# A change to a kernel

A Trainium2 kernel in Tile. Each change is traced through the code before it is run; then its result is given, and at the end why.

## The inputs

The reference program's inputs, by name, type and shape:

~~~text
x: float32 [16, 1024, 256]
adj: int32 [16, 1024, 1024]
L0_gnn_W: float32 [256, 256]
L0_gnn_a: float32 [4, 128]
L1_gnn_W: float32 [256, 256]
L1_gnn_a_src: float32 [4, 64]
L1_gnn_a_dst: float32 [4, 64]
L2_gnn_W: float32 [4, 256, 64]
L2_gnn_a_src: float32 [4, 5, 64]
L2_gnn_a_dst: float32 [4, 5, 64]
L2_gnn_bias: float32 [4, 64]
L2_gnn_ln_gamma: float32 [4, 64]
L2_gnn_ln_beta: float32 [4, 64]
L3_gnn_W: float32 [256, 256]
L3_gnn_a: float32 [1, 512]
~~~

## The kernel

This version passes the check below. Parts that the changes do not touch are left out, as marked.

~~~python
import math
from contextlib import ExitStack
import concourse.bass as bass
import concourse.tile as tile
from concourse import mybir
from concourse.masks import make_identity
from concourse._compat import with_exitstack
F32 = mybir.dt.float32
BF16 = mybir.dt.bfloat16
I32 = mybir.dt.int32
I16 = mybir.dt.int16
FP8 = mybir.dt.float8e4
# ... lines 13 to 16 left out
AX = mybir.AxisListType
P = 128
# ... lines 19 to 40 left out
):
    nc = tc.nc
    B, N, F = x.shape
    H, T, HO = a_src_2.shape
    NB = N // P
    KC = F // P
    HALF = 512
    NH = N // HALF
    SLOPE = (0.2, 0.2, 0.01, 0.2)
    HEADS = (H, H, H, 1)
    NSRC = (H, H, T * H, 1)
    VW = F + T * H
    const = ctx.enter_context(tc.tile_pool(name="const", bufs=1))
    state = ctx.enter_context(tc.tile_pool(name="state", bufs=1))
    work = ctx.enter_context(tc.tile_pool(name="work", bufs=3))
    small = ctx.enter_context(tc.tile_pool(name="small", bufs=4))
    ps_t = ctx.enter_context(tc.tile_pool(name="ps_t", bufs=2, space=bass.MemoryType.PSUM))
    ps_o = ctx.enter_context(tc.tile_pool(name="ps_o", bufs=2, space=bass.MemoryType.PSUM))
    ps_m = ctx.enter_context(tc.tile_pool(name="ps_m", bufs=2, space=bass.MemoryType.PSUM))
    ident = const.tile([P, P], F32, name="ident")
# ... lines 61 to 67 left out
    def rows(src: bass.AP, offset: int, dims: list, name: str, pool, **kw):
        t = pool.tile([P] + [n for _, n in dims], F32, name=name, **kw)
        nc.sync.dma_start(t, bass.AP(tensor=src.tensor, offset=src.offset + offset, ap=[[0, P]] + dims))
        return t
    wa, wd = [], []
    for layer in range(4):
        wa.append(const.tile([P, KC, F + NSRC[layer]], F32, name=f"wa{layer}"))
        wd.append(const.tile([P, KC, NSRC[layer]], F32, name=f"wd{layer}"))
# ... lines 76 to 82 left out
    with tc.tile_pool(name="prep", bufs=3) as prep:
        w3_in = prep.tile([P, KC, F], F32, name="w3_in")
        nc.sync.dma_start(w3_in, w_3.rearrange("(c p) f -> p c f", p=P))
        for k in range(KC):
            pw = ps_m.tile([P, HALF], F32, name="pm")
# ... lines 88 to 90 left out
        def fold(layer: int, row: bass.AP, to: bass.AP, n: int, k: int):
            prod = prep.tile([P, F], F32, name="prod")
            nc.vector.tensor_mul(prod, wa[layer][:, k, :F], row)
            nc.vector.tensor_reduce(to, prod.rearrange("p (h d) -> p h d", h=n), AX.X, ALU.add)
        for side in range(2):
# ... lines 96 to 98 left out
            for k in range(KC):
                for layer, r, n in ((0, r0, H), (1, r1, H), (3, r3, 1)):
                    to = wd[layer][:, k, :] if side else wa[layer][:, k, F:]
                    fold(layer, r if n == 1 else r.rearrange("p h d -> p (h d)"), to, n, k)
            for t in range(T):
                r2 = rows((a_src_2, a_dst_2)[side], t * HO, [[T * HO, H], [1, HO]], f"a2_{side}_{t}", prep, tag="r2")
                for k in range(KC):
                    to = wd[2][:, k, t * H : (t + 1) * H] if side else wa[2][:, k, F + t * H : F + (t + 1) * H]
# ... lines 107 to 149 left out
    def over_rows(layer: int, col: int, to: bass.AP):
        for s in range(NH):
            pb = ps_m.tile([P, HALF], F32, name="pm")
# ... lines 153 to 161 left out
    def attend(layer: int, logits: list, mx: bass.AP, src, po: bass.AP, heads: list, sums: bass.AP):
# ... lines 163 to 165 left out
        src = zeros[:, :n] if src is None else src
# ... lines 167 to 186 left out
    def attention(layer: int, pool, finish):
# ... lines 188 to 192 left out
        for nb in range(NB):
# ... lines 194 to 202 left out
            sums = small.tile([P, H], F32, name="sums")
# ... lines 204 to 212 left out
    def attention_by_type(pool, finish):
        v = v_all[0]
        for h in range(H):
# ... lines 216 to 218 left out
            for nb in range(NB):
# ... lines 220 to 235 left out
                sums = small.tile([P, H], F32, name="sums")
                attend(2, [lt], mx[:, 0:1], None, po, [h], sums)
                inv = small.tile([P, H], F32, name="inv")
                nc.vector.reciprocal(inv[:, 0:1], sums[:, 0:1])
                d = slice(h * HO, (h + 1) * HO)
# ... lines 241 to 249 left out
    def finish_2(nb: int):
        by_head = lambda ap: ap.rearrange("p (h d) -> p h d", h=H)
        wide = lambda ap: ap.unsqueeze(2).to_broadcast([P, H, HO])
# ... lines 253 to 255 left out
        s = small.tile([P, 4, H], F32, name="s")
        nc.vector.tensor_reduce(s[:, 0, :], by_head(o), AX.X, ALU.add)
        nc.vector.tensor_scalar_mul(s[:, 0, :], s[:, 0, :], 1.0 / HO)
# ... lines 259 to 261 left out
        nc.vector.tensor_reduce(s[:, 1, :], by_head(sq), AX.X, ALU.add)
        nc.vector.tensor_scalar(s[:, 2, :], s[:, 1, :], 1.0 / HO, 1e-6, ALU.mult, ALU.add)
# ... lines 264 to 269 left out
    def graph(b, nxt):
        worst = small.tile([P, 1], F32, name="worst")
        nc.vector.tensor_reduce(worst, off01, AX.X, ALU.max)
        pf = ps_m.tile([P, HALF], F32, name="pm")
        nc.tensor.transpose(pf[0:1, :P], worst, ident)
        far_max = small.tile([1, 1], F32, name="far_max")
        nc.vector.tensor_reduce(far_max, pf[0:1, :P], AX.X, ALU.max)
        typed = small.tile([1, 1], I32, name="typed")
        nc.vector.tensor_scalar(typed, far_max, 0.25 * N + 1.0, None, ALU.is_gt)
# ... lines 279 to 283 left out
        with tc.tile_pool(name="l0", bufs=1) as pool:
            attention(0, pool, finish_0)
        if nxt is not None:
            load_x(nxt)
        with tc.tile_pool(name="l1", bufs=1) as pool:
            attention(1, pool, finish_1)
        with tc.If(has_types > 0) as cmp:
            with tc.tile_pool(name="l2t", bufs=1) as pool:
                attention_by_type(pool, finish_2)
        with cmp.Else():
            with tc.tile_pool(name="l2", bufs=1) as pool:
                attention(2, pool, finish_2)
        for nb in range(NB):
            mask(nb, ALU.is_le)
        if nxt is not None:
# ... lines 299 to 303 left out
        with tc.tile_pool(name="l3", bufs=1) as pool:
# ... lines 305 to 310 left out
LEAST = 2.0**-40
LIVE = 4
# ... lines 313 to 318 left out
FETCH = 15000.0
APART = 5000.0
X_APART = 2000.0
LANDS = 8000.0
BY_DVE = 2
ROW_LEAD = 3
STAGGER = 4
V_ONES = 2
# ... lines 327 to 333 stand in the diff
LOADED = 8
ROWS = 1
ATTS = 3
YS = 2
MANY = 4
PACE = 0.0
AHEAD = 52
TURNS = 2
# ... lines 342 to 348 left out
MARGIN = {"PE": M_PE, "ACT": M_ACT, "DVE": M_DVE}
# ... lines 350 to 353 left out
ORDER = (
# ... lines 355 to 361 left out
LATER = 30
LAST = 0
SPREAD = 0
SOONER = 300.0
AT_ONCE = -(10**6)
ACT_STATS = (0,)
SETTLE = 83.0
SECOND = 4000.0
# ... lines 370 to 381 stand in the diff
        self.free = dict.fromkeys(("PE", "ACT", "DVE", "POOL", "SP"), 0.0)
        self.now = 0.0
        self.mode = None
        self.last = None
        self.made = {}
    def spend(self, engine: str, busy: float, more: float = 0.0, reads=(), writes=()):
        start = self.free[engine] if engine == self.last else max(self.free[engine], self.now)
        start = max(start, *(self.made.get(name, 0.0) for name in reads), 0.0)
        self.last = engine
        self.free[engine] = start + busy
        self.now = start + busy + more
        for name in writes:
            self.made[name] = self.now
    def cost(self, engine: str, op: str, a: tuple, k: dict):
        size = lambda ap: math.prod(ap.shape[1:])
        aps = [v for v in (*a, *k.values()) if hasattr(v, "shape")]
        n = max(size(v) for v in aps)
        if engine == "PE":
# ... lines 400 to 408 left out
        if op == "dma_start":
            total = math.prod(a[0].shape) * mybir.dt.size(a[0].dtype)
            return (600.0 if engine == "POOL" else 400.0), 2200.0 + total / 180.0
        given = sum(size(v) == 1 for v in aps)
        if engine == "ACT":
            if "accum_out" in k:
                return 328.0 + 0.833 * n + 92.0 * (given - 1), ACT_LATE + 30.0
            if n == 1024:
                return 1000.0, ACT_LATE
            if n <= 64:
                return 100.0 + 0.7 * n + (0.0, 50.0, 187.0)[min(given, 2)], ACT_LATE
            return 50.0 + 0.833 * n + 114.0 * given + (40.0 if given == 2 else 0.0), ACT_LATE
        if engine == "DVE":
# ... lines 422 to 425 left out
            if op == "scalar_tensor_tensor" and n == 512 and not given:
                return 716.0, DVE_LATE
            if op == "scalar_tensor_tensor" and n > 64 or n > 64:
                return 73.0 + 1.042 * n + 52.0 * given, DVE_LATE
# ... lines 430 to 437 left out
    def engine(self, eng, name: str):
        plan = self
        class Timed:
            def __getattr__(self, op):
                call = getattr(eng, op)
                def timed(*a, **k):
                    r = call(*a, **k)
                    aps = [v.tensor.name for v in (*a, *k.values()) if hasattr(v, "shape")]
                    own = [n for n in aps if not n.startswith(LARGE)]
                    plan.spend(name, *plan.cost(name, op, a, k), own[aps[0] in own :], own[: aps[0] in own])
# ... lines 448 to 451 left out
def kernel_body(ctx: ExitStack, tc: tile.TileContext, *args: bass.AP):
    nc = tc.nc
    keep = ctx.enter_context(tc.tile_pool(name="keep", bufs=1))
    wrong = keep.tile([1, 1], I32, name="wrong")
    fast_path(tc, keep, wrong, *args)
    again = nc.values_load(wrong[0:1, 0:1], min_val=0, max_val=1)
# ... lines 458 to 460 left out
def fast_path(
# ... lines 462 to 464 left out
    wrong: bass.AP,
    x: bass.AP,
    adj: bass.AP,
    w_0: bass.AP,
    a_0: bass.AP,
# ... lines 470 to 481 left out
):
    nc = tc.nc
    ctx.enter_context(tc.manual_schedule())
    plan = Plan()
    pe, act, dve, pool, sp = (
        plan.engine(e, name)
        for e, name in (
            (nc.tensor, "PE"),
# ... lines 490 to 492 left out
            (nc.sync, "SP"),
        )
    )
    G, N, F = x.shape
    H, T, HO = a_src_2.shape
    NB = N // P
    KC = F // P
    QUAD = 4
    NQ2 = NB // 2
    SLOPE = (0.2, 0.2, 0.01, 0.2)
    HEADS = (H, H, H, 1)
    LAYERS = len(HEADS)
    WIDTH = [F // n + 2 for n in HEADS]
    VW = max(n * w for n, w in zip(HEADS, WIDTH))
    MAXN = max(HEADS)
    const = ctx.enter_context(tc.tile_pool(name="const", bufs=1))
    ident = const.tile([P, P], F32, name="ident")
    make_identity(nc, ident)
# ... lines 511 to 518 left out
    greatest = const.tile([P, G * LAYERS], F32, name="greatest")
    sums = const.tile([P, G * NB], F32, name="sums")
    def rows(src: bass.AP, offset: int, dims: list):
        return bass.AP(tensor=src.tensor, offset=src.offset + offset, ap=[[0, P]] + dims)
    wa = [const.tile([P, KC, HEADS[i], WIDTH[i]], F32, name=f"wa{i}") for i in range(LAYERS)]
# ... lines 524 to 527 left out
    work = ctx.enter_context(tc.tile_pool(name="work", bufs=2))
    small = ctx.enter_context(tc.tile_pool(name="small", bufs=4))
# ... lines 530 to 534 left out
    def keep_warm(count: int):
        for _ in range(count):
            nc.tensor.transpose(scratch[:, :P], ident, ident)
    keep_warm(WARM)
    class Graph:
        pass
    class Unit:
        pass
    banks = [0.0] * BANKS
    spare = []
    def free_banks():
        if not spare and at_tile[0] == len(tiles) and not covered and opened and all(opened):
            spare.append(0)
            banks.extend(opened[-2:])
        mine = [k for k in range(BANKS) if banks[k] is not None]
        if spare and banks[BANKS + spare[0] % 2] is not None:
            mine.append(BANKS + spare[0] % 2)
        return mine
    def free_bank():
        mine = free_banks()
        return max(1.0, min(banks[k] for k in mine)) if mine else False
    def bank():
        k = min(free_banks(), key=lambda k: banks[k])
        banks[k] = None
        if k >= BANKS:
            spare[0] += 1
            return ps_o.tile([P, 512], F32, name="po"), k
        return ps_p.tile([P, 512], F32, name=f"pp{k}"), k
    def drop(k: int):
        banks[k] = plan.now
    def free_for(u: "Unit"):
        return free_bank() or (u is main[0] and free_wide())
    def bank_for(u: "Unit"):
        if free_bank() and (u is not main[0] or not free_wide() or free_bank() <= free_wide()):
            t, k = bank()
            return t, lambda: drop(k)
        t, k = wide_bank()
        return t[:, :512], lambda: leave_wide(k)
    wide_free = [0.0, 0.0]
    def free_wide():
        return max(1.0, min((t for t in wide_free if t is not None), default=0.0)) if any(t is not None for t in wide_free) else False
    def wide_bank(dt=F32):
        k = wide_free.index(min(t for t in wide_free if t is not None))
        wide_free[k] = None
        return ps_r.tile([P, 4096 // mybir.dt.size(dt)], dt, name=f"r{k}"), k
    def leave_wide(k: int):
# ... lines 581 to 636 stand in the diff
            or g.b == 1
            and layers[0][0].g.here
# ... lines 639 to 644 stand in the diff
        for k in range(pieces):
            c, q = k * 2 // pieces, k % (pieces // 2)
            some = slice(q * NB // pieces, (q + 1) * NB // pieces)
            of = x[g.b].rearrange("(q p c) f -> c p q f", p=P, c=2)[c][:, some]
            if k and g.b > 1:
                apart = plan.free["SP"] + X_APART
                yield "SP", lambda: apart
            sp.dma_start(g.x[:, c * NQ2 + some.start : c * NQ2 + some.stop, :], of)
        g.here = plan.now
    def load_edges(g: "Graph"):
        old = layers[g.b - LIVE][-1] if g.b >= LIVE else None
        yield "POOL", lambda: (
# ... lines 657 to 663 stand in the diff
        if g.b:
            near = dram.tile([N, N // 2], BF16, name="near", bufs=2)
            to = near.bitcast(FP8)
# ... lines 667 to 675 stand in the diff
                g.at.append(plan.now + 1000.0)
            g.loaded = g.at[0]
            add(g.until + 2 * STEPS, looked_over(g), g.at[-1] + LOOK)
            add(g.until + 2 * STEPS, settled(g), g.at[-1] + LOOK)
            return
        pieces = pieces_of(g)
        for k in range(0, N, N // pieces):
            yield "POOL", lambda: g.cast
            pool.dma_start(to[k : k + N // pieces, :], adj[g.b, k : k + N // pieces, :])
            g.cast = plan.free["POOL"] + (APART if g.b > 1 else APART_1)
        there = plan.now + (FETCH if g.b <= 1 else LANDS)
        for q in range(NQ2):
            yield "SP", lambda: there
            sp.dma_start(g.edges[:, q, :], near[:, q * P : (q + 1) * P], transpose=True)
        g.loaded = plan.now + 3000.0
        g.at = [g.loaded] * NQ2
        add(g.until + 2 * STEPS, looked_over(g), plan.now)
        add(g.until + 2 * STEPS, settled(g), plan.now)
    def settled(g: "Graph"):
        yield "POOL", lambda: max(g.loaded, 1.0)
        nc.gpsimd.drain()
        plan.spend("POOL", SETTLE * pieces_of(g))
    def pieces_of(g: "Graph"):
        return NB if g.b > 1 else 4
    def looked_over(g: "Graph"):
        e = g.edges.bitcast(FP8)
        for k in range(2 * NQ2):
            yield "ACT", lambda: max(g.loaded, 1.0)
            seen = work.tile([P, N], FP8, name="seen", bufs=1)
            at = g.b * NB + k
            of = e[:, k // 2, (k % 2) * N : (k % 2 + 1) * N]
            act.activation(seen, of, AF.Square, bias=-0.5, accum_out=sums[:, at : at + 1], saturate=False)
        g.checked = True
    def mask(g: "Graph", j: int):
        e = g.edges[:, j % NQ2, :].bitcast(FP8)
        return e.rearrange("p (n r c) -> p r n c", r=2, c=2)[:, :, :, j // NQ2]
# ... lines 712 to 714 left out
    def free_for_all(u: "Unit", count: int):
        if count == 1:
            return free_for(u)
        mine = sorted(banks[k] for k in free_banks())
        return len(mine) >= count and max(1.0, mine[count - 1])
    def normal(es: list, rs: bass.AP):
        u = es[0].u
        for e in es:
            e.hn = []
            for i in range(2):
                at = nb = 2 * e.pair + i
                e.hn.append(work.tile([P, F], F32, name="hn", bufs=2 * TURNS))
                (dve if i and (u is main[0] or either()[1] == "DVE") else pool).tensor_scalar(
                    e.hn[-1], u.g.x[:, nb, :], rs[:, 0, at : at + 1], rs[:, 2, at : at + 1], ALU.add, ALU.mult
                )
# ... lines 730 to 736 stand in the diff
        for e in es:
            ph, e.leave = bank_for(u)
            e.ph = ph.rearrange("p (k i n) -> p k i n", k=KC, i=2)
            for i in range(2):
                for k in range(KC):
                    pe.transpose(e.ph[:, k, i, :], e.hn[i][:, k * P : (k + 1) * P], ident)
            e.turned = plan.now
        for e in es:
            yield "ACT", None, AT_ONCE
            e.hT = work.tile([P, KC, 2 * P], F32, name="hT", bufs=PAIRS)
            act.activation(e.hT, e.ph.rearrange("p k i n -> p k (i n)"), AF.Relu)
            e.leave()
            for i in range(2):
                add(u.until, project(e, i), plan.now)
# ... lines 751 to 757 stand in the diff
                at = i * P + c
                pe.matmul(
                    pv[c : c + P // 2, :width],
                    e.hT[:, k, at : at + P // 2],
                    wa[u.layer][:, k, :, :].rearrange("p h e -> p (h e)"),
                    start=(k == 0),
                    stop=(k == KC - 1),
                )
        e.left -= 1
        e.read = plan.now
        yield "ACT", None, AT_ONCE
        act.copy(u.v[:, 2 * e.pair + i, :width], pv[:, :width])
        left()
        u.left -= 1
        u.there = plan.now
# ... lines 773 to 784 left out
    def prepare(u: "Unit"):
        n, w, layer = u.n, u.w, u.layer
        slope = SLOPE[layer]
        width = n * (w + 2)
        by_act = layer in ACT_STATS and u.g.b >= BY_ACT and (layer < 3 or u.g.b < G - 2)
        yield "ACT" if by_act else "DVE", lambda: (
            (u.held is None or u.held.v_done)
            and u.g.here
            and (u.past is None or len(u.past.finished) == u.past.n)
            and max(u.g.here, *(u.past.finished.values() if u.past else (0.0,)))
        )
        if n > 1 or u.g.b >= G - 2:
# ... lines 797 to 800 left out
        plan.now = max(plan.now, u.g.here)
        xt = u.g.x
        st = small.tile([P, NB, 2, 3], F32, name="st", bufs=2)
        rs = small.tile([P, 3, NB], F32, name="rs", bufs=4)
        if by_act:
            for i in range(2 * NB):
                if i == NB:
                    yield "POOL", None
# ... lines 809 to 811 left out
                seen = work.tile([P, N], FP8, name="seen", bufs=1)[:, : 2 * F].bitcast(BF16)
# ... lines 813 to 818 left out
                    act.activation(seen, xt[:, b, :], AF.Identity, accum_out=st[:, b, 0, 0:1])
            yield "POOL", None
            pool.tensor_scalar(rs[:, 1, :], st[:, :, 1, 0], 1.0 / F, 1e-5, ALU.mult, ALU.add)
            pool.tensor_tensor(rs[:, 2, :], rs[:, 1, :], neg_half, ALU.pow)
        else:
            for i in range(NB):
                if i:
                    yield "DVE", None
                dve.bn_stats(st[:, i].rearrange("p c s -> p (c s)"), xt[:, i, :])
# ... lines 828 to 833 stand in the diff
                all(e.turned for e in pairs[-TURNS : len(pairs) - TURNS + count])
                and max([1.0] + [e.turned for e in pairs[-TURNS : len(pairs) - TURNS + count]])
            )
            es = []
            for k in range(count):
                e = Unit()
                e.u, e.pair, e.turned, e.left, e.at = u, pair + k, False, 2, len(pairs)
                pairs.append(e)
                es.append(e)
            g = normal(es, rs)
            add(u.until, g, 0.0, next(g))
        yield "DVE", lambda: not u.left and u.there
# ... lines 846 to 853 left out
        dve.tensor_reduce(mx, v[:, :, :, w : w + 2].rearrange("p b h c -> p c h b"), AX.X, ALU.max)
        if u is main[0]:
            keep_warm(WARM_MAX)
        yield "PE", free_bank
        pm, k = bank()
        turned(pm, mine[:, 1, :])
        yield "DVE", None, AT_ONCE
        top = small.tile([P, 1], F32, name="top", bufs=3)
        dve.tensor_reduce(top, pm[:, : P // 2], AX.X, ALU.max)
        drop(k)
        yield "ACT", None
        act.activation(
            diag[:, : 4 * n].rearrange("p (f c) -> p f c", f=2),
            ident.rearrange("p (f c) -> p f c", f=2)[:, :, : 2 * n],
# ... lines 868 to 870 left out
        yield "PE", free_bank, u.until
        if u is main[0]:
            keep_warm(WARM_TOP)
        pa, k = bank()
        for half in range(0, P, P // 2):
            pe.matmul(pa[half : half + P // 2, : 4 * n], ones, diag[:, : 4 * n])
        yield "DVE", None, AT_ONCE
        c = small.tile([P, 4, MAXN], F32, name="c", bufs=2)
        S, D, U, L = (c[:, i, :n] for i in range(4))
        dve.tensor_reduce(c[:, 0:2, :n], pa[:, : 4 * n].rearrange("p (f c h) -> p c h f", f=2, c=2), AX.X, ALU.max)
        drop(k)
        wide = lambda ap: ap.unsqueeze(2).to_broadcast([P, n, NB])
        arg = small.tile([P, 5, MAXN, NB], F32, name="arg", bufs=2)[:, :, :n, :]
        eng, name = (dve, "DVE") if u is main[0] else either()
        yield name, None, u.until
        eng.tensor_sub(arg[:, 0], s, wide(S))
        u.fac = small.tile([P, 2, n, NB], F32, name=f"fac{n}", bufs=3)
        def others():
            eng, name = (dve, "DVE") if u is main[0] else either()
# ... lines 890 to 902 left out
            yield "POOL", None
            add(u.until, flatten(u, v), plan.now)
        add(u.until, others(), plan.now)
        yield "ACT", None, u.until
        near_end = mine[:, 0, : n * NB].rearrange("p (h b) -> p h b", h=n)
        act.activation(near_end, arg[:, 0], AF.Exp, scale=1.0 - slope)
        u.inv = small.tile([P, n, NB], F32, name=f"inv{n}", bufs=3)
        direct = u is main[0] or n == 1 and u.g.b >= G - DIRECT
        if direct:
            emptied = lambda: n > 1 or u.before is None or len(u.before.ps) == u.before.many * NB
# ... lines 913 to 925 stand in the diff
                add(u.until + LATE, last_layer(u), plan.now)
                return
            else:
                yield "DVE", None, AT_ONCE
                over = units.tile([P, N], F32, name="rows_one", bufs=1)
                dve.tensor_copy(over, pr)
                leave_wide(k)
                u.row.append((over, plan.now))
                add(u.until + LATE, last_layer(u), plan.now)
                return
        yield "PE", free_bank, u.until
        pr, k = bank()
        turned(pr, mine[:, 0, :])
        yield "DVE", None, AT_ONCE
        row = small.tile([P, P // 2], F32, name="row", bufs=1)
        dve.tensor_copy(row, pr[:, : P // 2])
        drop(k)
        yield "SP", None, u.until
        line = dram.tile([MAXN * NB, P], F32, name="line")
        for half in range(0, P, P // 2):
            sp.dma_start(line[: n * NB, half : half + P // 2], row[half : half + n * NB])
        flat = line[: n * NB]
        for h in range(len(u.row), n):
            yield "SP", lambda: (u.before is None or len(u.before.ps) == u.before.many * NB) if n == 1 else taken(ROWS, 4 * u.turn + h)
            if n > 1:
                over = units.tile([P, N], F32, name="rows", bufs=ROWS)
            else:
                over = units.tile([P, N], F32, name="rows_one", bufs=1)
            sp.dma_start(over, bass.AP(tensor=flat.tensor, offset=flat.offset + h * N, ap=[[0, P], [1, N]]))
            u.row.append((over, plan.now))
        if n == 1:
            add(u.until + LATE, last_layer(u), plan.now)
    def turned(to, of):
        for half in range(0, P, P // 2):
            pe.matmul(to[half : half + P // 2, : P // 2], of, ident[:, half : half + P // 2])
    def taken(count: int, k: int):
        k -= count
        return k < 0 or main[k // H].weighed > k % H
    def with_bias(u: "Unit", v: bass.AP):
        yield "POOL", lambda: not flats or (flats[-1].gathered == 2 * H and flats[-1].last)
        flats.append(u)
        u.vals = units.tile([P, NB, VW], F32, name="v_flat", bufs=1)
        to = u.vals.rearrange("p b (h e) -> p b h e", h=u.n)
        bias = bias_r.rearrange("p (h e) -> p h e", h=u.n)
        for b in range(0, NB, 2):
            if b:
                yield "POOL", None
            pool.tensor_add(
                to[:, b : b + 2, :, : u.w],
                v[:, b : b + 2, :, : u.w],
                bias.unsqueeze(1).to_broadcast([P, 2, u.n, u.w]),
            )
        u.biased = plan.now
    def flatten(u: "Unit", v: bass.AP):
        to = v
        if u.layer == 2:
            yield "POOL", lambda: hasattr(u, "biased") and u.biased
            to = u.vals.rearrange("p b (h e) -> p b h e", h=u.n)
        flat = u.fac[:, 1].rearrange("p h b -> p b h")
        for b in range(0, NB, 2):
            eng, name = either()
            yield name, None
            eng.tensor_mul(
                to[:, b : b + 2, :, : u.w],
                to[:, b : b + 2, :, : u.w],
                flat[:, b : b + 2].unsqueeze(3).to_broadcast([P, 2, u.n, u.w]),
            )
        pool.tensor_copy(to[:, :, :, u.w], flat)
        u.flat = plan.now
    half_n = N // 2
# ... lines 996 to 998 left out
    def room():
        return min((t for t in p_free if t is not None), default=None)
    def numerators():
        k = p_free.index(room())
        p_free[k] = None
        p_holds[k] = 2
        return probs.tile([P, N], F32, name=f"p{k}"), k
    def leave(k: int, holds: int = 1):
        p_holds[k] -= holds
        if not p_holds[k]:
            p_free[k] = plan.now
    rowed = [0]
    flats = []
    def row_due():
        if rowed[0] == len(main) * H or rowed[0] * NB - at_tile[0] > ROW_LEAD or not free_wide():
# ... lines 1014 to 1021 left out
        u.across[h] = r, k, plan.now
        u.weighed += 1
    def cover(u: "Unit", h: int, j: int):
        r, at, _ = u.across[h]
# ... lines 1026 to 1071 left out
    def gather():
        u, i, h, j, p, slot, _ = covered.pop(reach()[1])
# ... lines 1074 to 1079 left out
        at = h * (w + 2)
        for q in range(QUAD):
            for c in range(0, P, P // 2):
                pe.matmul(
                    po[c : c + P // 2, q, :],
                    p[:, q * P + c : q * P + c + P // 2],
                    u.vals[:, j, at : at + w + 1],
# ... lines 1087 to 1090 left out
        leave(slot)
        g[1] += 1
        if g[1] == NB:
            u.gathered, u.last = u.gathered + 1, plan.now
            u.v_done = u.v_done or u.shared and u.gathered == 2 * H
# ... lines 1096 to 1098 left out
    room_for_y = lambda: len(ys) < YS or (ys[-YS] is not None and max(1.0, ys[-YS]))
    taking = {}
    def evacuate(u: "Unit", i: int, h: int, po, turn: int):
        w = u.w
        q = slice(i * QUAD, (i + 1) * QUAD)
        yield "ACT" if u.shared else "DVE", lambda: finishing[0] < ATTS or (u, h) in taking
# ... lines 1105 to 1108 left out
        if u.shared:
            act.copy(att[:, q, :], po)
# ... lines 1111 to 1121 left out
    def either():
        idle = at_tile[0] == len(tiles) and plan.free["DVE"] <= plan.free["POOL"] + SOONER
        return (dve, "DVE") if idle else (pool, "POOL")
    def finish(u: "Unit", h: int, att, total):
        n, w = u.n, u.w
        at = h * (w + 2)
        wide = lambda ap: ap.unsqueeze(2).to_broadcast([P, NB, w])
        row = lambda ap: ap[:, h * w : (h + 1) * w].unsqueeze(1).to_broadcast([P, NB, w])
        xs = u.g.x[:, :, h * w : (h + 1) * w]
        eng, name = either()
        if u.shared:
            yield "DVE", None
# ... lines 1134 to 1139 left out
        if u.layer == 2:
            eng.tensor_add(att, att, u.v[:, :, at : at + w])
            u.added += 1
            u.v_done = u.added == n
            yield "DVE", None
            s = small.tile([P, 4, NB], F32, name="s", bufs=ATTS)
            st = small.tile([P, NB, 2, 3], F32, name="st64", bufs=ATTS)
# ... lines 1147 to 1151 left out
            if name == "DVE":
                yield "DVE", None
# ... lines 1154 to 1163 left out
                yield name, None
            eng.tensor_mul(att, att, row(gamma_r))
            eng.tensor_add(att, att, row(beta_r))
        eng.tensor_add(xs, att, xs)
        finishing[0] -= 1
        u.finished[h] = plan.now
        if len(u.finished) == n:
            u.spent = True
            yield "DVE", None
# ... lines 1173 to 1178 stand in the diff
            and hasattr(u, "flat")
            and at_tile[0] >= u.gate
            and not row_due()
            and (late[0] < LATE_TILES or (at_tile[0] == len(tiles) and room() is not None and late[0] < TILES - 1))
        )
        free = lambda: due() and free_wide() and max(u.g.loaded, u.ready, free_wide())
        soon = lambda: u.ready and at_tile[0] == len(tiles) and room() and late[0] < TILES - 1 and max(u.ready, room())
        begun = at_tile[0]
        part = N // u.many
        for i in range(u.many):
            if i == 1:
                add(u.until + LATE_SUMS, last_sums(u), plan.now)
            for j in range(0, NB, u.many):
                if u.kept:
                    yield "DVE", soon
                    late[0] += 1
                    cover_late(u, i, j, u.kept[0][:, i * part : (i + 1) * part])
                    continue
                yield "ACT", free, begun + LATE + int((i * NB + j) * SPREAD)
                late[0] += 1
                r, at = wide_bank()
                act.copy(r[:, :part], u.row[0][0][:, i * part : (i + 1) * part])
                yield "DVE", room, at_tile[0]
                cover_late(u, i, j, r[:, :part])
                leave_wide(at)
        if u.kept:
            leave_wide(u.kept[1])
    def last_sums(u: "Unit"):
        w = u.w
        begun = at_tile[0]
        half = NB // u.many
        def adds(po, nb: int, j: int):
            tile_of, slot, there = u.ps[nb // half * NB + j]
            q = nb % half
            plan.now = max(plan.now, there)
# ... lines 1214 to 1221 left out
            if q == half - 1:
                late[0] -= j % u.many == u.many - 1
                leave(slot)
        def result(po, nb: int):
# ... lines 1226 to 1228 left out
            ys.append(None)
            dve.scalar_tensor_tensor(y, po[:, :w], inv, u.g.x[:, nb, :], ALU.mult, ALU.add)
            return y
        last = u is layers[-1][-1]
        def leaves(po, k, nb: int):
            yield "DVE", room_for_y
# ... lines 1235 to 1237 left out
            else:
# ... lines 1239 to 1242 left out
                ys.append(None)
                yield "ACT", None
                act.activation(y, po[:, :w], AF.Copy, scale=inv)
            drop(k)
            if not last:
                eng, name = either()
                yield name, None
                eng.tensor_add(y, y, u.g.x[:, nb, :])
            made = plan.now + (0.0 if last else STORE)
            yield "SP", lambda: made
            sp.dma_start(rows_of(out[u.g.b])[nb // NQ2, nb % NQ2], y)
            ys[mine] = plan.now
            u.out += 1
            if u.out == NB:
# ... lines 1257 to 1262 stand in the diff
        if last:
            yield "PE", lambda: there(0) and free_bank() and len(banks) > BANKS and all(t is not None for t in banks) and max(there(0), *banks)
            free = [bank() for _ in range(4)]
            for j in range(NB):
                if j:
                    yield "PE", lambda: there(j)
                for nb in range(half):
                    adds(free[nb][0], nb, j)
            for nb in range(half):
                add(-(10**6), leaves(free[nb][0], free[nb][1], nb), plan.now)
            first = half
        for nb in range(first, NB):
            for j in range(NB):
                t = nb // half * NB + j
                yield "PE", lambda: there(t) and (j or free_bank()) and max(there(t), 0.0 if j else free_bank()), begun + int((nb * NB + j) * PACE) + LATE_SUMS
                if j == 0:
                    po, k = bank()
# ... lines 1280 to 1289 stand in the diff
            u = Unit()
            u.g, u.layer, u.n, u.w = g, layer, HEADS[layer], F // HEADS[layer]
            u.finished, u.row, u.weighed, u.spent, u.left = {}, [], 0, False, NB
            u.ps, u.out = [], 0
            u.many = 2 if b == G - 1 else MANY
            u.across, u.gathered, u.v_done, u.added = {}, 0, False, 0
            u.gate, u.kept = 0, None
            u.shared, u.ready = layer < 2, 0.0
            layers[b].append(u)
    main = [layers[b][k] for b, k in ORDER]
    assert G == len(ORDER) // 3 and len(set(ORDER)) == len(ORDER)
    STEPS = H * NB
    turn = {(u.g.b, u.layer): k * STEPS for k, u in enumerate(main)}
    turn_of = {u: k for k, u in enumerate(main)}
    begins = []
    for b, us in enumerate(layers):
        us[0].g.until = turn[b, 0] - LOADED
        begins.append((turn[b, 0] - EARLY, load(us[0].g), us[0].g.until))
        begins.append((turn[b, 0] - EARLY_EDGES, load_edges(us[0].g), us[0].g.until))
        for k, u in enumerate(us):
            u.past = us[k - 1] if k else None
            if u.n > 1:
                at = turn[b, k] // STEPS
                u.turn = at
                u.held = main[at - 3] if at >= 3 else None
                u.until = turn[b, k]
                begins.append((turn[b, k] - AHEAD, prepare(u), u.until))
            else:
                u.held = layers[b - V_ONES][k] if b >= V_ONES else None
                u.before = layers[b - 1][k] if b else None
                if b >= G - 2:
                    u.held = main[b - G - 1] if len(main) > 2 else None
                if b == G - 3:
                    u.gate = len(main) * STEPS - HOLD
                u.until = turn[b, 2] + 2 * STEPS + STEPS // 2 if b < G - 1 else -(10**5)
# ... lines 1325 to 1330 stand in the diff
        jobs.append([until, ready, *(first or next(gen))[:2], gen])
    first = sorted(range(NB), key=lambda j: (j % NQ2, j))
    tiles = [(u, h, j) for u in main for h in range(H) for j in (first if u is main[0] else range(NB))]
    while True:
        while begins and (begins[0][0] <= at_tile[0] or not jobs):
            _, gen, until = begins.pop(0)
            add(until, gen, 0.0)
        can = []
        def offer(engine, ready, until, what):
            can.append((max(plan.free[engine], ready), until, engine, what))
        if row_due():
            offer("ACT", row_due(), at_tile[0], "row")
        if at_tile[0] < len(tiles) and room() is not None:
            u, h, j = tiles[at_tile[0]]
            if h in u.across and u.g.loaded and u.ready:
                offer("DVE", max(u.across[h][-1], u.g.at[j % NQ2], u.ready, room()), at_tile[0] + SLACK, "cover")
        first = reach()
        if first:
            offer("PE", first[0], at_tile[0] + SLACK, "gather")
        for job in jobs:
            ready = job[3] is None or job[3]()
# ... lines 1352 to 1355 left out
        if not can:
            assert not jobs and not begins and at_tile[0] == len(tiles), "nothing can go on"
            break
        best = {}
        for e in ("SP", "POOL", "DVE", "ACT", "PE"):
# ... lines 1361 to 1365 left out
        plan.now, plan.last = when, None
        if what == "row":
# ... lines 1368 to 1370 left out
            at_tile[0] += 1
        elif what == "gather":
            gather()
        else:
            step = next(what[4], None)
            if step is None:
                jobs.remove(what)
            else:
# ... lines 1379 to 1395 stand in the diff
    "L0_gnn_W",
    "L0_gnn_a",
    "L1_gnn_W",
    "L1_gnn_a_src",
    "L1_gnn_a_dst",
    "L2_gnn_W",
    "L2_gnn_a_src",
    "L2_gnn_a_dst",
# ... lines 1404 to 1409 left out
def build(shapes):
    import concourse.bacc as bacc
    nc = bacc.Bacc("TRN2", target_bir_lowering=False, num_devices=1)
    args = [
        nc.dram_tensor(f"in_{n}_dram", s, mybir.dt.from_np(t), kind="ExternalInput").ap() for n, s, t in shapes
    ]
    args.append(nc.dram_tensor("out_0_dram", shapes[0][1], F32, kind="ExternalOutput").ap())
# ... lines 1417 to 1426 left out
~~~

## The check

Each version is built for the chip and then run in the instruction-level simulator with its race detector on. The run must end, and the outputs must be finite and agree with the reference within bounds. A version can fail by a data race, a semaphore race, a deadlock, NaN or inf, wrong values, a read of memory that it has not written, or a refusal by the build. The simulator fills memory that was never written with NaN and refuses most reads of bytes that still belong to an earlier tile. Tile gives a tile its slot at its first write; tiles of one tag take their slots in the order in which the code first writes them, while other ready work may be reordered; a deadlock over slots is found when the kernel is built. The race detector takes semaphore waits and drains, with what follows from them, as order. Queue order serves between TensorE's matmuls and transposes, except in the row-tile case below; on another engine it does not order a compute instruction's write after an earlier compute instruction's read, whatever the distance. It also counts as data races, when nothing orders them, two engines on one PSUM bank and 32-partition quadrant, reads included; two matmuls from different row tiles of one tiling mode into one bank and quadrant; and two Pool instructions in which different Q7 cores both read or both write the same 16 partitions, the cores being counted from each operand's start partition. A wait on an engine's compute instruction covers its earlier compute instructions. Most reads of SBUF or PSUM bytes last written under another tensor's name are refused, padding included.

## Change 1, to the kernel above

~~~diff
--- before.py
+++ after.py
@@ -327,7 +327,7 @@
 STORE = 2000.0
 HOLD = 100
 DIRECT = 3
-FOLD = 25000.0
+FOLD = 15000.0
 DELAY = 12000.0
 EARLY = 100
 EARLY_EDGES = 110
@@ -370,12 +370,13 @@
 APART_1 = 2000.0
 BLOCK = 5000.0
 LOOK = 25000.0
-WARM = 66
+WARM = 36
 WARM_MAX = 4
-WARM_TOP = 5
-WARM_ROW = 6
+WARM_TOP = 4
+WARM_ROW = 5
 BY_ACT = 2
-FOLD_POOL = (1, 2, 3)
+DIRECT_HEADS = 2
+WARM_FOLD = 20
 LARGE = ("v_", "x_cur", "mask", "sums", "near", "greatest", "p0", "p1", "p2", "p3", "p4", "p5", "p6", "p7", "p8", "p9", "r_", "po", "pl", "pp", "row", "hT", "raw", "inv")
 class Plan:
     def __init__(self):
@@ -581,56 +582,78 @@
         wide_free[k] = plan.now
     folded = {}
     def weights(layer: int):
-        yield "SP", lambda: layers[0][0].g.x is not None and (DELAY * layer + 1.0)
+        own = layers[0][0]
+        yield "SP", lambda: own.g.x is not None and (
+            layer == 0 or (layer < 2 or layer - 2 in folded) and own.row and len(own.row) > DIRECT_HEADS and own.row[DIRECT_HEADS][1] + DELAY * (layer - 1) + 1.0
+        )
         p, slot = numerators()
         n = HEADS[layer]
         w = F // n
-        a = p[:, : 2 * F].rearrange("p (c h e) -> p c h e", c=2, h=n)
-        prod = p[:, 2 * F : 3 * F].rearrange("p (h e) -> p h e", h=n)
-        vectors = (
-            [(a_0, c * HO, [[2 * HO, H], [1, HO]]) for c in range(2)],
-            [(e, 0, [[HO, H], [1, HO]]) for e in (a_src_1, a_dst_1)],
-            [(e, 0, [[T * HO, H], [1, HO]]) for e in (a_src_2, a_dst_2)],
-            [(a_3, c * F, [[F, 1], [1, F]]) for c in range(2)],
-        )[layer]
+        given, turned_w = (p[:, i * KC * F : (i + 1) * KC * F].rearrange("p (c f) -> p c f", c=KC) for i in range(2))
+        edge = small.tile([P, 32], F32, name=f"edge{layer % 2}", bufs=1)
+        dve.memset(edge, 0.0)
         if n == 1:
-            there, other = numerators()
-            there = there[:, : KC * F].rearrange("p (c f) -> p c f", c=KC)
-            sp.dma_start(there, w_3.rearrange("(c p) f -> p c f", p=P))
-        for k in range(KC):
-            f = slice(k * P, (k + 1) * P)
-            if n > 1:
-                of = (
-                    w_2[:, f, :].rearrange("h p e -> p h e")
-                    if layer == 2
-                    else (w_0, w_1)[layer][f, :].rearrange("p (h e) -> p h e", h=H)
+            turned_w = given
+        if layer == 2:
+            for k in range(KC):
+                sp.dma_start(
+                    given[:, k].rearrange("p (h e) -> p h e", h=H),
+                    w_2[:, k * P : (k + 1) * P, :].rearrange("h p e -> p h e"),
                 )
-                sp.dma_start(wa[layer][:, k, :, :w], of)
-        for c in range(2):
-            sp.dma_start(a[:, c], rows(*vectors[c]))
+        else:
+            sp.dma_start(given, (w_0, w_1, None, w_3)[layer].rearrange("(c p) f -> p c f", p=P))
+        part = lambda src, offset, dims: bass.AP(tensor=src.tensor, offset=src.offset + offset, ap=dims)
+        if n == 1:
+            of_edge = edge[:, : 2 * KC].rearrange("p (k c) -> p k c", k=KC)
+            for c in range(2):
+                sp.dma_start(of_edge[:, :, c], part(a_3, c * F, [[1, P], [P, KC]]))
+        else:
+            of_edge = edge[:, : KC * 2 * n].rearrange("p (k c) -> p k c", k=KC)
+            for i in range(2):
+                to = edge[i * HO : (i + 1) * HO, 2 * i : 2 * i + 24].rearrange("p (k z) -> p k z", z=12)
+                for c in range(2):
+                    src, offset, apart = (
+                        (a_0, i * 2 * HO + c * HO, 2 * HO),
+                        ((a_src_1, a_dst_1)[c], i * HO, HO),
+                        ((a_src_2, a_dst_2)[c], i * T * HO, T * HO),
+                    )[layer]
+                    sp.dma_start(to[:, :, c], part(src, offset, [[1, HO], [2 * apart, KC]]))
         if layer == 2:
             for t, e in ((bias_r, bias_2), (gamma_r, gamma_2), (beta_r, beta_2)):
                 sp.dma_start(t, rows(e, 0, [[1, F]]))
         landed = plan.now + (FOLD if layer else 4000.0)
+        yield "PE", lambda: free_bank() and max(landed, free_bank())
+        pw, at = bank()
+        for k in range(KC):
+            for c in range(KC):
+                to = c * KC + k
+                pe.transpose(pw[:, to * P : (to + 1) * P], given[:, k, c * P : (c + 1) * P], ident)
+        yield "ACT", None, AT_ONCE
         if n == 1:
-            for k in range(KC):
-                yield "PE", lambda: free_bank() and max(landed, free_bank())
-                pw, at = bank()
+            act.copy(wa[layer][:, :, 0, :F], pw.rearrange("p (k f) -> p k f", k=KC))
+        else:
+            act.copy(turned_w, pw.rearrange("p (c f) -> p c f", c=KC))
+            act.copy(wa[layer][:, :, :, :w], given.rearrange("p k (h e) -> p k h e", h=n))
+        drop(at)
+        yield "PE", free_bank, AT_ONCE + 1
+        pa, at = bank()
+        for k in range(KC):
+            for half in range(0, P, P // 2):
                 for c in range(KC):
-                    pe.transpose(pw[:, c * P : (c + 1) * P], there[:, c, k * P : (k + 1) * P], ident)
-                yield "DVE", None, AT_ONCE
-                dve.tensor_copy(wa[layer][:, k, 0, :F], pw[:, :F])
-                drop(at)
-            leave(other, 2)
-        for c in range(2):
-            for k in range(KC):
-                name = "POOL" if layer in FOLD_POOL else "DVE"
-                yield name, lambda: landed
-                (pool if layer in FOLD_POOL else dve).tensor_mul(prod, wa[layer][:, k, :, :w], a[:, c])
-                yield "DVE", None
-                dve.tensor_reduce(wa[layer][:, k, :, w + c], prod, AX.X, ALU.add)
+                    pe.matmul(
+                        pa[half : half + P // 2, k * 2 * n : (k + 1) * 2 * n],
+                        turned_w[:, c, k * P + half : k * P + half + P // 2],
+                        of_edge[:, c],
+                        start=(c == 0),
+                        stop=(c == KC - 1),
+                    )
+        yield "ACT", None, AT_ONCE
+        act.copy(wa[layer][:, :, :, w : w + 2], pa[:, : KC * 2 * n].rearrange("p (k h c) -> p k h c", k=KC, h=n))
+        drop(at)
         leave(slot, 2)
         folded[layer] = plan.now
+        if not layer:
+            keep_warm(WARM_FOLD)
     def load(g: "Graph"):
         yield "SP", lambda: (g.b < LIVE or layers[g.b - LIVE][0].g.done) and (
             g.b == 0
@@ -639,6 +662,7 @@
             and layers[0][0].g.here + SECOND
             or g.b > 1
             and layers[g.b - 1][0].g.here
+            and len(layers[0][0].row) > DIRECT_HEADS
         )
         g.x = graphs.tile([P, NB, F], F32, name="x_cur")
         pieces = NB if g.b > 1 else 2
@@ -657,7 +681,8 @@
             (old is None or len(old.ps) == old.many * NB and old.g.checked)
             and (g.b == 0 or layers[g.b - 1][0].g.loaded)
             and (g.b > 1 or g.here)
-            and max(1.0, plan.now if old is None else old.ps[-1][2])
+            and (g.b != 1 or len(layers[0][0].g.at) == NQ2)
+            and max([1.0] + ([layers[g.b - 1][0].g.loaded or 0.0] if g.b else []) + (layers[0][0].g.at if g.b == 1 else []) + ([] if old is None else [old.ps[-1][2]]))
         )
         g.cast = 1.0
         g.edges = graphs.tile([P, NQ2, N], BF16, name="mask")
@@ -667,9 +692,12 @@
         if g.b == 0:
             pool.tensor_copy(sums[:, 0:1], g.x[:, NB - 1, 0:1])
             blocks = [dram.tile([N, P], BF16, name=f"block{q}", bufs=1) for q in range(NQ2)]
+            begun = plan.now
             for q in range(NQ2):
+                if q == NQ2 // 2:
+                    yield "POOL", lambda: g.centred and max(1.0, g.centred)
                 pool.dma_start(blocks[q].bitcast(FP8), adj[0, :, q * 2 * P : (q + 1) * 2 * P])
-            there = [plan.now + BLOCK * (q + 1) for q in range(NQ2)]
+            there = [begun + BLOCK * (q + 1) for q in range(NQ2)]
             for q in range(NQ2):
                 yield "SP", lambda: there[q]
                 sp.dma_start(g.edges[:, q, :], blocks[q], transpose=True)
@@ -730,7 +758,8 @@
         made = plan.now + HN_LATE
         before = [pairs[e.at - PAIRS] for e in es if e.at >= PAIRS]
         yield "PE", lambda: (
-            free_for_all(u, len(es))
+            (u is main[0] or rowed[0])
+            and free_for_all(u, len(es))
             and not any(e.left for e in before)
             and max(made, free_for_all(u, len(es)), *(e.read for e in before))
         )
@@ -751,7 +780,7 @@
     def project(e, i: int):
         u = e.u
         width = u.n * (u.w + 2)
-        yield "PE", lambda: u.layer in folded and free_for(u) and max(folded[u.layer], free_for(u))
+        yield "PE", lambda: u.layer in folded and (u is main[0] or rowed[0]) and free_for(u) and max(folded[u.layer], free_for(u))
         pv, left = bank_for(u)
         for k in range(KC):
             for c in range(0, P, P // 2):
@@ -828,6 +857,7 @@
             eng, name = (dve, "DVE") if u is main[0] else either()
             yield name, None
             merged(st, rs, F, 1e-5, eng)
+            u.g.centred = plan.now
         count = 1 if u is main[0] or n == 1 and u.g.b == G - 1 else JOINED
         for pair in range(0, NB // 2, count):
             yield "POOL", lambda: (
@@ -913,13 +943,16 @@
             yield "PE", lambda: emptied() and free_wide(), u.until
             if u is main[0]:
                 keep_warm(WARM_ROW)
-            pr, k = wide_bank()
-            for b in range(NB):
-                pe.matmul(pr[:, b * P : (b + 1) * P], near_end[:, 0, b : b + 1].to_broadcast([P, P]), ident)
+            for h in range(DIRECT_HEADS if n > 1 else 1):
+                pr, k = wide_bank()
+                for b in range(NB):
+                    pe.matmul(pr[:, b * P : (b + 1) * P], near_end[:, h, b : b + 1].to_broadcast([P, P]), ident)
+                if n > 1:
+                    u.row.append((None, plan.now))
+                    u.across[h] = pr, k, plan.now
+                    rowed[0] = u.weighed = h + 1
             if n > 1:
-                u.row.append((None, plan.now))
-                u.across[0] = pr, k, plan.now
-                rowed[0] = u.weighed = 1
+                pass
             elif at_tile[0] == len(tiles):
                 u.kept = pr, k
                 u.row.append((None, plan.now))
@@ -1173,6 +1206,7 @@
             at = u.g.b * LAYERS + u.layer
             inv = u.inv.rearrange("p h b -> p (h b)")
             dve.tensor_reduce(greatest[:, at : at + 1], inv, AX.X, ALU.add)
+            summed.append(plan.now)
     def last_layer(u: "Unit"):
         due = lambda: (
             u.ready
@@ -1257,6 +1291,7 @@
                 yield "DVE", None
                 at = u.g.b * LAYERS + u.layer
                 dve.tensor_reduce(greatest[:, at : at + 1], u.inv[:, 0, :], AX.X, ALU.add)
+                summed.append(plan.now)
                 u.spent = u.g.done = True
         there = lambda t: len(u.ps) > t and u.ps[t][2]
         first = 0
@@ -1280,10 +1315,22 @@
                 adds(po, nb, j)
             add(-(10**6), leaves(po, k, nb), plan.now)
         u.v_done = True
+    bad = small.tile([P, 4], F32, name="bad", bufs=1)
+    summed = []
+    def others_right():
+        yield "DVE", lambda: len(summed) == G * LAYERS - 1 and all(us[0].g.checked for us in layers) and max(summed)
+        few = greatest[:, : G * LAYERS - 1]
+        dve.tensor_scalar(few, few, 1.0 / LEAST, None, ALU.is_le)
+        dve.tensor_reduce(bad[:, 0:1], few, AX.X, ALU.min)
+        yield "DVE", None
+        dve.tensor_scalar(sums, sums, N / 4.0, None, ALU.not_equal)
+        dve.tensor_reduce(bad[:, 1:2], sums, AX.X, ALU.max)
+        dve.tensor_tensor(bad[:, 3:4], bad[:, 1:2], bad[:, 0:1], ALU.is_ge)
+        dve.tensor_scalar(bad[:, 3:4], bad[:, 3:4], 1.0, None, ALU.add)
     layers = []
     for b in range(G):
         g = Graph()
-        g.here, g.x, g.at = 0.0, None, []
+        g.here, g.x, g.at, g.centred = 0.0, None, [], 0.0
         g.b, g.loaded, g.done, g.left, g.checked = b, False, False, NB, False
         layers.append([])
         for layer in range(LAYERS):
@@ -1325,6 +1372,7 @@
                 begins.append((turn[b, 2] + STEPS // 2, prepare(u), u.until))
     for layer in range(LAYERS):
         begins.append((-(10**6), weights(layer), turn[0, min(layer, 2)] + (layer > 2) * STEPS - 5 * STEPS // 4))
+    begins.append((len(main) * STEPS, others_right(), 10**6))
     begins.sort(key=lambda e: e[0])
     jobs = []
     def add(until, gen, ready, first=None):
@@ -1379,17 +1427,10 @@
                 wait = 0.0 if step[0] == engine else MARGIN.get(step[0], 40.0) if at_tile[0] < len(tiles) else 40.0
                 what[0] = step[2] if len(step) > 2 else what[0]
                 what[1:4] = [(when if step[0] == engine else plan.now) + wait, *step[:2]]
-    bad = small.tile([P, 4], F32, name="bad", bufs=1)
-    nc.vector.tensor_scalar(greatest, greatest, 1.0 / LEAST, None, ALU.is_le)
-    nc.vector.tensor_reduce(bad[:, 0:1], greatest, AX.X, ALU.min)
-    nc.vector.tensor_scalar(bad[:, 0:1], bad[:, 0:1], 1.0, None, ALU.not_equal)
-    nc.vector.tensor_scalar(sums, sums, N / 4.0, None, ALU.not_equal)
-    nc.vector.tensor_reduce(bad[:, 1:2], sums, AX.X, ALU.max)
-    nc.vector.tensor_tensor(bad[:, 2:3], bad[:, 0:1], bad[:, 1:2], ALU.max)
+    nc.vector.tensor_scalar(bad[:, 2:3], greatest[:, G * LAYERS - 1 :], 1.0 / LEAST, bad[:, 3:4], ALU.is_le, ALU.is_lt)
     pb = ps_p.tile([P, 512], F32, name="pp0")
     nc.tensor.transpose(pb[0:1, :P], bad[:, 2:3], ident)
-    nc.vector.tensor_reduce(bad[0:1, 3:4], pb[0:1, :P], AX.X, ALU.max)
-    nc.vector.tensor_copy(wrong, bad[0:1, 3:4])
+    nc.vector.tensor_reduce(wrong, pb[0:1, :P], AX.X, ALU.max)
 _INS = [
     "x",
     "adj",
~~~

### Trace

1. Hunks in order.
   - Constants: `FOLD`, `WARM`, `WARM_TOP` and `WARM_ROW` shrink; `DIRECT_HEADS = 2` and `WARM_FOLD` are new; `FOLD_POOL` goes.
   - `weights`: one p slot is cut into `given` and `turned_w`. New `edge0`/`edge1` tiles appear in `small`. Two PSUM banks are used in turn, and the edge columns come from matmuls.
   - `load` and `load_edges`: new gates, `g.centred`, and the edge DMAs of graph 0 split in two halves.
   - `normal` and `project`: PE gates on `rowed[0]`.
   - `prepare`: sets `centred` and takes two wide banks for heads 0 and 1.
   - `summed`, `others_right`: most of the final check moves earlier, and `bad` moves with it.
   - Tail: one `tensor_scalar` with a pointer operand, and a reduce straight into `wrong`.

2. Sizes. `z=12` and the 64-row halves fit F = 256, HO = 64, H = 4, KC = 2. The slot `p` is [128, 1024] fp32 when N = 1024. `given` takes columns 0:512 and `turned_w` 512:1024, so both fit exactly.

3. Are the edge columns placed right? `of_edge` views columns 0:16 as (k=2, c=8). Head h = 2k+i belongs to feature chunk k at rows i*64 to i*64+63, so its column is 8k + 2(2k+i) + c = 12k + 2i + c. The view `edge[i*HO:(i+1)*HO, 2*i : 2*i+24]` with z = 12 gives just that. First: k=0, i=0 gives 0 and 1. Last: k=1, i=1 gives 14 and 15. The upper slice bound is 26, below 32. The source steps `[2 * apart, KC]` from `i*...`, reaching head 2k+i. For `a_0` apart is 2*HO and c adds HO, agreeing with the old `[2*HO, H]` vectors; layer 2 uses T*HO, as before. Unfilled entries are zero from `dve.memset(edge, 0.0)`, traced before the DMAs, so Tile orders that overlap. No unwritten byte enters the matmul.

4. For n = 1, `edge[:, :4]` holds (k, c), and `[[1, P], [P, KC]]` puts a_3[c*F + 128k + p] there. `of_edge[:, c]` is then two columns, matching 2n = 2.

5. Transposes: `to = c*KC + k` runs over 0, 2, 1, 3, covering 512 columns, one bank. `pw[p, c, 128k+q] = given[q, k, 128c+p]`. For n > 1 that puts output features on partitions and input features along the free dimension. The matmul contracts output features, and `turned_w[:, c, k*P+half : +64]` yields 64 input rows of chunk k. For n = 1 the old code made wa[k][p, 128c+q] = w3[128c+q, 128k+p]; the new copy gives wa[c][p, 128k+q] = w3[128k+q, 128c+p], the same array. There `turned_w = given` has w_3 rows on partitions, so the contraction over rows equals the old sum along wa's free dimension.

6. Could the accumulation groups in `pa` damage each other? Per k and half the order is c=0 with start, then c=1 with stop, closed before the next start. The Trainium skill's PSUM page says the clear removes bits, not data, so finished columns of k=0 survive k=1's start. Every matmul uses all 128 rows; only column tiles differ. The final copy reads "(k h c)" = 2*4*2 = 16 columns, all written.

7. Tag reuse: `edge0` serves layers 0 and 2. Layer 2 requires `layer - 2 in folded`, set after the matmuls that read it. Layers 1 and 3 pair likewise.

8. Do the gates of `weights` form a cycle? Layer 1 waits for `own.row` longer than 2. Graph 0's layer 0 needs only `folded[0]`, whose gate is `g.x is not None`. Two direct entries are appended, then the SP loop starts at h = 2 with `taken(1, 2)`, i.e. k=1 and main[0].weighed 2 > 1. The row arrives; no cycle. h = 3 needs weighed > 2, met by the row step for head 2.

9. `numerators()` is called with no test of `room()`. If every slot were held, `p_free.index(None)` would take a used slot. Layers 1 to 3 now start after row 2, while covers also take slots. Layer 3 formerly took two slots and now takes one. Covers and gathers run in balance on lines partly left out, and the number of slots is unseen too. The printed lines do not show exhaustion, though this stays open as a build deadlock.

10. Two wide banks behind one test: the yield checks only one `free_wide()`, yet `wide_bank()` runs twice. Who could hold the other? `bank_for` gives wide banks only to `main[0]`, and `not u.left` passes only after every `left()`; `e.leave()` precedes each projection. `row_due` has no first row to serve yet and layer 3 is far off. Both are free. `near_end[:, h, ...]` for h = 1 is written, since the Exp covers n heads. `rowed[0]` becomes 2, so the next row step looks at entry 2, which holds a real tile, and it waits until at_tile is 13, when head 0's bank can have been left after 8 tiles. For n = 1 the range is 1, and `pr, k` survive the loop.

11. Gate `rowed[0]` on other units' turns: could a foreign pair block main[0]? main[0]'s pair p needs pair p-2 turned; a foreign untouched pair inserted between would stick. Graph 1's x begins at `here + SECOND`, then takes two 512 KiB pieces, each planned at 2200 + about 2900 ns, before its eight statistics. main[0]'s four pairs need far less by plan. Its test with count 1 also passes no later than a joined one's.

12. `load_edges` of graph 0 now waits for `g.centred`, set after `merged` in the DVE branch. `by_act` needs b >= 2, so graph 0 sets it. Graph 1 waits for `len(at) == NQ2`, and four appends occur. `load` for b > 1 yields True, a usable number.

13. `others_right`: `few` is columns 0:63 and `summed` must equal 63. The column not counted is graph 15's layer 3, whose sum follows its last output, and its layer is last by `u.before`. `checked` implies every `sums` column is written. The later write of column 63 is disjoint.
   - Logic: all good gives bad0 = 1, bad1 = 0, 0 >= 1 = 0, plus 1 is 1. The tail is (1 < 1) = 0.
   - Any earlier fault gives 2, and the tail is 1. A bad last column gives 0 < 1 = 1.
   - The pointer operand `bad[:, 3:4]` is fp32 [P, 1] beside an immediate, a legal mix.

14. The reduce writes int32 `wrong` from fp32 PSUM. It is a max over 0 and 1, so the value is exact. Whether the builder objects to an int32 reduce output is not printed; a max accumulates nothing. The edge DMAs have a strided last dimension, which the skill's DMA page calls one descriptor per element: slow, not illegal.

15. Weighing: layout, accumulation, gates and check logic all close. Open points are slot exhaustion in `numerators()` (a deadlock), an exact-count wait on `summed`, and the int32 reduce. The riskiest new access is the second `wide_bank()` behind one test; `not u.left` together with `left()` closes it. The forecast is that the version passes.

Verdict before the run: it passes the check (chance of passing: 77 in 100).

### Result

The version passed the check.

## Why change 1 passed

A near version deadlocked:

~~~text
DeadlockException: Deadlock detected!
Tile edge_825 (needed by I-826, InstMemset from kernel.py::444) is waiting for a slot of tag 'edge' (without tag= or offset=, a tile's tag is its name) of pool 'small' (bufs=1); all of that tag's slots are held by edge_586.
If the tiles on a line above must be live at the same time, raise bufs= for their tag or give some of them another tag.
  line 1462, in kernel: nc = build([(n, a.shape, a.dtype) for n, a in arrays.items()])
  line 1455, in build: with tile.TileContext(nc) as tc:
~~~

From that version to this one:

~~~diff
--- before.py
+++ after.py
@@ -328,5 +328,5 @@
 HOLD = 100
 DIRECT = 3
-FOLD = 25000.0
+FOLD = 15000.0
 DELAY = 12000.0
 EARLY = 100
@@ -371,10 +371,11 @@
 BLOCK = 5000.0
 LOOK = 25000.0
-WARM = 66
+WARM = 36
 WARM_MAX = 4
-WARM_TOP = 5
-WARM_ROW = 6
+WARM_TOP = 4
+WARM_ROW = 5
 BY_ACT = 2
 DIRECT_HEADS = 2
+WARM_FOLD = 20
 LARGE = ("v_", "x_cur", "mask", "sums", "near", "greatest", "p0", "p1", "p2", "p3", "p4", "p5", "p6", "p7", "p8", "p9", "r_", "po", "pl", "pp", "row", "hT", "raw", "inv")
 class Plan:
@@ -584,5 +585,5 @@
         own = layers[0][0]
         yield "SP", lambda: own.g.x is not None and (
-            layer == 0 or own.row and len(own.row) > DIRECT_HEADS and own.row[DIRECT_HEADS][1] + DELAY * (layer - 1) + 1.0
+            layer == 0 or (layer < 2 or layer - 2 in folded) and own.row and len(own.row) > DIRECT_HEADS and own.row[DIRECT_HEADS][1] + DELAY * (layer - 1) + 1.0
         )
         p, slot = numerators()
@@ -590,5 +591,5 @@
         w = F // n
         given, turned_w = (p[:, i * KC * F : (i + 1) * KC * F].rearrange("p (c f) -> p c f", c=KC) for i in range(2))
-        edge = small.tile([P, 32], F32, name="edge", bufs=1)
+        edge = small.tile([P, 32], F32, name=f"edge{layer % 2}", bufs=1)
         dve.memset(edge, 0.0)
         if n == 1:
@@ -652,4 +653,6 @@
         leave(slot, 2)
         folded[layer] = plan.now
+        if not layer:
+            keep_warm(WARM_FOLD)
     def load(g: "Graph"):
         yield "SP", lambda: (g.b < LIVE or layers[g.b - LIVE][0].g.done) and (
@@ -680,5 +683,5 @@
             and (g.b > 1 or g.here)
             and (g.b != 1 or len(layers[0][0].g.at) == NQ2)
-            and max(1.0, plan.now if old is None else old.ps[-1][2], *(layers[0][0].g.at if g.b == 1 else ()))
+            and max([1.0] + ([layers[g.b - 1][0].g.loaded or 0.0] if g.b else []) + (layers[0][0].g.at if g.b == 1 else []) + ([] if old is None else [old.ps[-1][2]]))
         )
         g.cast = 1.0
~~~

The easiest place to break is the reuse of the `edge` slot. The near version gave every layer `name="edge", bufs=1`. Its gate for layers 1 to 3 asked only for the row entry plus `DELAY * (layer - 1)`.

Layer 1 can start only once `own.row` has three entries, which needs projections and so `folded[0]`. Layer 0's edge is therefore finished by then. Layer 2's gate time lies 12000 after layer 1's, while layer 1's fold waits `FOLD`, then 25000, after its loads. So layer 2's `dve.memset(edge, 0.0)` was written ahead of layer 1's matmuls on `of_edge`. The message fits: `edge_825`, needed by an `InstMemset`, waits for the slot held by `edge_586`. These are likely layers 2 and 1, since the message names no layer.

This version uses `edge{layer % 2}` and adds `(layer < 2 or layer - 2 in folded)`. Layer 2 takes `edge0` after `folded[0]`, and layer 3 takes `edge1` after `folded[1]`. `folded[layer]` is set after the last edge matmul is written, so each reader precedes the next first write. The rule, that a slot is taken at the first write and in code order within a tag, comes from the check's text; the message confirms the wait. `FOLD` at 15000 still exceeds 12000, so the shorter constant alone would not give that order (not run).

On a chip. No chip run of this version is shown, and a pass in the simulator leaves that open.

The trace in hindsight. Step 7 decided it. It ties `edge0` and `edge1` to `layer - 2 in folded`, which is exactly what the near version lacked. Step 15 ranks the second `wide_bank()` as riskiest, though the near run broke at the edge tag.



Some steps rest on unprinted lines. Step 9 lacks the number of slots, and step 10 the rest of `row_due` after its first test. Step 13's "last by u.before" is thin, because that gate tests `len(u.before.ps)` and not the earlier sum.

The pass settles, for this build, slot exhaustion in `numerators()`, the exact-count wait on `summed`, and the int32 reduce into `wrong`.

To carry over. When per-layer setup jobs gated by planned times share a one-slot tag, check that the next job's first write is gated on the earlier job's last read having been written, not on an estimated delay.
